# A change to a kernel

A Trainium2 kernel in raw Bass. Each change is traced through the code before it is run; then its result is given, and at the end why.

## The inputs

The reference program's inputs, by name, type and shape:

~~~text
x: float32 [3125, 160]
src: int32 [103125]
dst: int32 [103125]
edge_attr_4: float32 [103125, 4]
edge_attr_64: float32 [103125, 64]
node_vec1: float32 [3125, 1]
L0_gnn_lin1_ws: float32 [64, 64]
L0_gnn_lin1_wv: float32 [32, 32]
L0_gnn_fc_w1: float32 [64, 64]
L0_gnn_fc_w2: float32 [64, 224]
L0_gnn_sc_ws: float32 [64, 96]
L0_gnn_sc_wv: float32 [32, 32]
L0_gnn_lin2_ws: float32 [96, 96]
L0_gnn_lin2_wv: float32 [128, 32]
L1_gnn_W1: float32 [64, 64]
L1_gnn_W2: float32 [32, 64]
L1_gnn_W3: float32 [64, 32]
L1_gnn_W4: float32 [32, 32]
L1_gnn_W5: float32 [32, 32]
L1_gnn_Ws: float32 [64, 64]
L1_gnn_Wv: float32 [32, 32]
~~~

## The kernel

This version passes the check below. Parts that the changes do not touch are left out, as marked.

~~~python
import numpy as np
from contextlib import ExitStack
import concourse.bass as bass
# ... lines 4 to 9 stand in the diff
RMAX = bass.bass_isa.ReduceOp.max
P = 128
N = 3125
E = 103125
NT = -(-N // P)
NPAD = NT * P
S_CH, V_CH = 64, 32
VC = 3 * V_CH
D = S_CH + VC
W_N = 2 * S_CH + 3 * V_CH
S_OUT = 96
PRE = S_OUT + VC
TILES = 7
CHUNKS = ((0, 4), (4, 7))
GROUP = TILES * P
UNROLL = 4
GROUPS = -(-E // GROUP)
ITERS = GROUPS // UNROLL
assert GROUPS == ITERS * UNROLL
E_PAD = GROUPS * GROUP
REAL = -(-E // P) - (GROUPS - 1) * TILES
SHORT = tuple(tuple(u == UNROLL - 1 and REAL <= a for a, b in CHUNKS) for u in range(UNROLL))
TOP, LOW = (0, 1, 4, 5), (2, 3, 6)
HID = len(TOP) * P
HALVES = 2
PAIR = UNROLL // HALVES
WIN = 32
ACC_W = NPAD + WIN
EPS = 1e-5
BLOCKS = 14
MSG = BLOCKS * WIN
# ... lines 41 to 46 left out
ROWS = (S_OUT, D // 2)
PLANES_OF = (((1, 3, 4), tuple(range(PLANES[0]))), (tuple(range(PLANES[1])),) * 2)
BATCH = 5
ROOT_AT = (2, 7, 12, 17)
ROOTS = (0, 18, NT)
# ... lines 52 to 60 stand in the diff
assert LEAD == PERIOD - 1
ROW_TILES = (2, 2)
# ... lines 63 to 66 left out
RAW = TILES + CHUNKS[0][1]
RAW_SLOTS = 4
# ... lines 69 to 71 left out
def build(nc, x, node_vec, x_node, src_idx, src_rows0, src_rows1, src_by_row, node_id, dst_idx, edge_sh, edge_feat, ident, iota, lin_sc, lin_sc_scale,
          fc1, fc2, big0, big0_scale, l1_pair, l1_pair_scale, l1_out, l1_out_scale, out):
    table = [nc.dram_tensor(f"node_table_{l}", (NPAD, D), F32, kind="Internal").ap() for l in range(2)]
# ... lines 75 to 79 left out
    with ctx:
        def sb(name, shape, dt=F32):
            return ctx.enter_context(nc.sbuf_tensor(name, shape, dt))
        def ps(name, shape):
# ... lines 84 to 102 stand in the diff
        span = sb("span", [1, GROUPS])
        place = sb("place", [1, GROUPS])
        place_i = sb("place_i", [1, GROUPS], I32)
        turns_f = sb("turns_f", [1, 1])
        turns_i = sb("turns_i", [1, 3], I32)
# ... lines 108 to 110 left out
        warm = sb("warm", [P, 1])
        ident_sb = sb("ident_sb", [P, P])
# ... lines 113 to 119 stand in the diff
        raw_var = sb("raw_var", [P, RAW, 2])
        raw_k = sb("raw_k", [P, RAW])
# ... lines 122 to 132 left out
        shift = sb("shift", [P, NT])
        sig = sb("sig", [P, 4, S_OUT])
        val = sb("val", [P, 4, D])
        g = sb("g", [P, UNROLL * TILES + 2, D])
# ... lines 137 to 148 stand in the diff
        big0_k = prod[:, 0, :, :].rearrange("p t c -> p (t c)")[:, 0:PLANES[0] * PRE].rearrange("p (m c) -> p m c", c=PRE)
        w_ps = ps("w_ps", [P, 2, 4, 256])
        banks = w_ps[:].rearrange("p h t c -> p (h t c)").rearrange("p (b c) -> p b c", c=512)
        hid_ps = ps("hid_ps", [P, HID])
        sums = ps("sums", [P, 2, 512])
        mixed = ps("mixed", [P, 512])
# ... lines 155 to 160 stand in the diff
        x_in = [sem(f"x_in{b}") for b in range(len(batches))]
        dst_in = sem("dst_in")
# ... lines 163 to 225 left out
        h1_ready = sem("h1_ready")
        h1_by_dve = sem("h1_by_dve")
        scaled = sem("scaled")
        rows1_out = sem("rows1_out")
        added = sem("added")
        weights_ready = sem("weights_ready")
# ... lines 232 to 237 stand in the diff
        pieces = [range(*ends) for ends in PIECES]
        by_dve = [tiles for tiles in pieces if tiles[0] >= BY_ACT]
        thirds = [range(t, min(t + THIRD, NT)) for t in range(0, NT, THIRD)]
# ... lines 241 to 247 stand in the diff
            for t in tiles:
                last = nc.vector.bn_stats(stats[:, t, :], X[:, t, :])
            last.then_inc(stats_done, 1)
            dve.wait_ge(stats_done, n + 1)
            for t in tiles:
                last = nc.vector.bn_aggr(mean_var[:, t, :], stats[:, t, :])
            last.then_inc(var_done, 1)
# ... lines 255 to 526 left out
        def edge_layer(layer):
# ... lines 528 to 533 left out
            gathered = [[sem(L + f"gathered{u}{h}") for h in range(len(CHUNKS))] for u in range(UNROLL)]
            hid_done = sem(L + "hid_done")
            silu_done = sem(L + "silu_done")
            w_done = sem(L + "w_done")
            prod_done = sem(L + "prod_done")
            hot_done = sem(L + "hot_done")
            sel_done = sem(L + "sel_done")
            agg_done = sem(L + "agg_done")
            turn_done = sem(L + "turn_done")
            lin2_done = sem(L + "lin2_done")
            lin2_copied = sem(L + "lin2_copied")
            acc_done = sem(L + "acc_done")
            gather_begun = sem(L + "gather_begun")
# ... lines 547 to 575 stand in the diff
                total = eng.value_load(turns_i[0:1, 2:3], min_val=1, max_val=-(-N // WIN))
                return eng.Fori(0, total)
            def pass_over(eng, r):
                end = eng.snap(GROUPS * r + GROUPS)
                eng.wait_ge(acc_done, end)
                eng.sem_inc(pass_left, 1)
# ... lines 582 to 602 left out
            def slot(p, u, j):
                if u == UNROLL - 1 and j >= CHUNKS[1][0] and 0 <= p < ROW_TILES[layer]:
                    n = j - CHUNKS[1][0]
                    return (UNROLL * TILES - 3 + 2 * n) if p == 0 else (UNROLL * TILES - 2 + n)
                return u * TILES + j
            def by_row_at(p, u, j):
                return j == TILES - 1 and u == UNROLL - 1 and 0 <= p < ROW_TILES[layer]
# ... lines 610 to 619 left out
            def begin_rows(eng, i, f, e, again):
                if again:
                    eng.wait_ge(prod_done if own_weights else agg_done, eng.snap((2 if own_weights else 1) * UNROLL * f))
                eng.wait_ge(by_row_in[layer][i], eng.snap(16 * e + 16))
                eng.sem_inc(pass_left, 1)
            def sync(sp):
# ... lines 626 to 628 left out
                with passes(sp) as r:
                    q = sp.snap(ITERS * r)
                    sp.wait_ge((rows_out, rows1_out)[layer], 16 * (len(HEAD_PIECES), len(pieces))[layer])
                    sp.sem_inc(pass_left, 1)
# ... lines 633 to 635 left out
                    with sp.Fori(1, PERIODS) as k:
                        e = sp.snap(PERIODS * r + k)
                        for part in range(PERIOD):
                            it = sp.snap(PERIOD * k + part)
# ... lines 640 to 646 stand in the diff
                                sp.dma_start(g[:, 0:RAW, :].rearrange("p t c -> p (t c)"), first_rows).then_inc(first_landed, 16)
                                sp.wait_ge(first_landed, sp.snap(16 * r + 16))
                                sp.sem_inc(first_back, 1)
# ... lines 650 to 656 left out
                    sp.wait_ge(named_in[layer], end)
                    rows_end(sp, 0, r)
            def rows_end(eng, i, r):
                eng.wait_ge(by_row_in[layer][i], eng.snap(16 * PERIODS * r + 16 * (PERIODS + 1)))
                eng.sem_inc(pass_left, 1)
            def sync_turn(sp, f, it, part, e, k):
                a, b = sum(PARTS[:part]), sum(PARTS[:part + 1])
                some = a + (b - a) // 4
# ... lines 665 to 671 stand in the diff
                if part == PERIOD - 1:
                    load_by_row(sp, 0, k + 1)
            def more_feat(sp, f, it, h):
                if own_weights:
                    used = sp.snap(UNROLL * f + (h + 1) * PAIR)
                    sp.wait_ge(hid_done, used)
                    if isinstance(it, int):
# ... lines 679 to 687 stand in the diff
                brought = own_weights and u * TILES + CHUNKS[h][1] <= RAW
                if brought and isinstance(it, int) and it == 0:
                    eng.wait_ge(first_ready, u * TILES + CHUNKS[h][1])
                    eng.wait_ge(first_back, eng.snap(pass_of[eng] + 1))
                    return
                turns = eng.snap((ITERS - 1) * pass_of[eng] + it) if SHORT[u][h] or brought else f
                eng.wait_ge(gathered[u][h], ours * turns + (0 if brought else ours))
            def gpsimd(pool):
                def gather(f, it, u):
                    skip = max(0, min(RAW - u * TILES, TILES)) if own_weights and it == 0 else 0
                    if skip == TILES:
                        return
                    if own_weights and it == 1 and u == 0:
                        pool.wait_ge(first_out, 16)
                    if it:
                        used = pool.snap((2 if own_weights else 1) * (UNROLL * f + (u + 1 - UNROLL)))
# ... lines 704 to 719 stand in the diff
                    pool.sem_inc(gather_begun, 1)
                    for it in range(ITERS):
                        f = pool.snap(q + it)
                        for u in range(UNROLL):
                            gather(f, it, u)
                    if own_weights:
                        for h, (a, b) in enumerate(RAW_SETS):
                            pool.wait_ge(raw_in[h], 16 * (b - a))
                        nc.gpsimd.tensor_tensor(pool_sb[:, 1:2], pool_sb[:, 0:1], pool_sb[:, 0:1], ALU.add).then_inc(pool_set, 1)
                        pool.wait_ge(pool_set, pool.snap(r + 2))
                        pool.sem_inc(pool_seen, 1)
                    pass_over(pool, r)
            def scalar(act):
                def silu(f, o, s):
                    act.wait_ge(hid_done, UNROLL * f + (o + 1))
                    if s is None or s >= 2:
                        act.wait_ge(w_done, 2 * UNROLL * f + (2 * o - 2))
                    nc.scalar.activation(hid[:, o % 2, :], hid_ps[:], ACT.Silu,
                                         scale=float(S_CH) ** -0.5).then_inc(silu_done, 1)
# ... lines 739 to 753 stand in the diff
                    part = (p + 1) % PERIOD
                    tile = e if part else e + 1
                    n = part * UNROLL + o
                    shares = SHARES[layer]
# ... lines 758 to 763 left out
                def stage(f, it, o, s, p, e, k):
                    if own_weights:
                        if s == GROUPS - 1:
# ... lines 767 to 781 stand in the diff
                        if s is None or s + 1 < GROUPS:
                            silu(f, o + 1, None if s is None else s + 1)
                    if o % UNROLL == own_weights and (s is None or s >= UNROLL):
                        copy(f, 1 if o >= UNROLL else 0)
                    row_part(f, it, o, s, p, e, k)
                if ROW_TILES[layer] == 2:
                    load_by_row(act, 1, 0)
                with passes(act) as r:
                    stages(act, r, stage, GROUPS + 2)
                    if ROW_TILES[layer] == 2:
                        rows_end(act, 1, r)
            def vector(dve):
                def select(f, it, o, s):
                    if s is None or s >= 2:
                        dve.wait_ge(agg_done, UNROLL * f + (o - 1))
# ... lines 797 to 800 left out
                    nc.vector.tensor_tensor(hot[:, 0:n, :], steps.unsqueeze(1).to_broadcast([P, n, WIN]),
                                            rel[:, at].unsqueeze(2).to_broadcast([P, n, WIN]),
                                            ALU.is_equal).then_inc(hot_done, 1)
                    dve.wait_ge(hot_done, UNROLL * f + (o + 1))
                    nc.vector.tensor_tensor(sel[:, o % 2, 0:n, :].rearrange("p t (k n) -> p t k n", k=4),
# ... lines 806 to 831 stand in the diff
                    b = min(b, tiles_of(s))
                    n = b - a
                    w = w_ps[:, h, 0:n, :]
                    at = [slot(p, u, j) for j in range(a, b)]
# ... lines 836 to 857 left out
                def turn(f, o, s):
                    dve.wait_ge(agg_done, UNROLL * f + (o + 1))
                    if o % UNROLL == 0 and s != 0:
                        dve.wait_ge(lin2_done, f)
                    nc.vector.transpose(turned_all[:, o % UNROLL, 0:planes, :].rearrange("p c n -> p (c n)"),
                                        sums[:, o % 2, 0:width]).then_inc(turn_done, 1)
                def accumulate(f, it, some, end):
                    at = it if end else it - 1
                    bases = [dve.value_load(place_i[0:1, bass.ds(UNROLL * at + o, 1)], min_val=0, max_val=NPAD) for o in some]
                    for o, base in zip(some, bases):
# ... lines 868 to 872 left out
                        nc.vector.tensor_tensor(to, to, lin_out[:, :, o * WIN:(o + 1) * WIN], ALU.add).then_inc(acc_done, 1)
                def stage(f, it, o, s, p, e, k):
                    if s == 0:
                        dve.wait_ge(node_id_in, 16)
                        if own_weights:
                            dve.wait_ge(named_in[layer], 16 * f + 16)
# ... lines 879 to 889 stand in the diff
                            products(f, it, o, 0, s, p, e)
                            if tiles_of(s) == TILES:
                                products(f, it, o, 1, s, p, e)
                            if o == UNROLL - 1 and s != GROUPS - 1:
                                if s == GROUPS - 1 - UNROLL:
                                    dve.wait_ge(named_in[layer], 16 * f + 32)
# ... lines 896 to 904 stand in the diff
                    if o >= UNROLL:
                        if o == UNROLL + 1:
                            accumulate(f, it, range(UNROLL), 1)
                    elif o >= 2 and (s is None or UNROLL <= s < GROUPS - 2):
# ... lines 909 to 915 left out
            def tensor(pe):
# ... lines 917 to 924 left out
                def edge_weights(f, o, h, s):
                    if h == 0:
                        pe.wait_ge(silu_done, UNROLL * f + (o + 1))
                    if s is None or s >= 1:
                        pe.wait_ge(prod_done, 2 * UNROLL * f + (2 * o + h - 1))
                    a, b = CHUNKS[h]
                    for j in range(2):
                        for part, k in ((TOP, 0), (LOW, 1)):
                            if 2 * h + j < len(part) and part[2 * h + j] < tiles_of(s):
                                at = slice(k * S_CH, (k + 1) * S_CH)
                                last = nc.tensor.matmul(w_ps[:, h, part[2 * h + j] - a, 0:W_N],
                                                        hid[at, o % 2, (2 * h + j) * P:(2 * h + j + 1) * P], fc2_sb[at, :],
                                                        tile_position=(k * S_CH, 0), start=True, stop=True)
                    last.then_inc(w_done, 1 if tiles_of(s) == TILES else 2)
                def aggregate(f, it, o, s, p, e):
                    n = tiles_of(s)
# ... lines 941 to 947 stand in the diff
                    for j in range(n):
                        if not own_weights and j in (a for a, b in CHUNKS):
# ... lines 950 to 957 stand in the diff
                        if own_weights:
                            for k in range(4):
                                c, step = PLANE_AT[k]
                                at = slice(k * WIN, (k + 1) * WIN)
                                row = prod[:, o % 2, j, c * WIN:c * WIN + step * width]
                                row = row.rearrange("p (m s n) -> p m s n", s=step, n=WIN)[:, :, 0, :]
                                last = nc.tensor.matmul(sums[at, o % 2, 0:width].rearrange("p (m n) -> p m n", n=WIN),
                                                        sel[:, o % 2, j, at], row,
                                                        tile_position=(0, k * WIN), **first_last)
                        else:
# ... lines 968 to 979 stand in the diff
                    pe.wait_ge(turn_done, UNROLL * f + UNROLL * end)
                    for r in range(2):
                        of = PLANES_OF[layer][r]
                        for m in of:
                            last = nc.tensor.matmul(lin_ps[:, r, :].rearrange("p (u n) -> p u n", n=WIN),
                                                    big[:, m, r * rows_of:(r + 1) * rows_of], turned_all[:, :, m, :],
                                                    start=(m == of[0]), stop=(m == of[-1]))
                    last.then_inc(lin2_done, 1)
                def stage(f, it, o, s, p, e, k):
# ... lines 989 to 1000 stand in the diff
                        if s == 0:
                            hidden(f, 0, 0)
                        if s is None or s < GROUPS:
# ... lines 1004 to 1023 left out
        def tensor_mid(pe):
# ... lines 1025 to 1033 left out
            for m in range(PLANES[1]):
# ... lines 1035 to 1039 left out
                last.then_inc(comp_done, 1)
            pe.wait_ge(comp_copied, PLANES[1])
        def scalar_mid(act):
# ... lines 1043 to 1049 left out
            for t in range(NT):
                gate(t)
            root(act, parts[0], 0, var1_step, root1_done)
            act.wait_ge(norm1_ready, 1)
# ... lines 1054 to 1059 stand in the diff
                nc.scalar.activation(big1_sb[:, m, :], banks[:, m % BANKS, 0:D], ACT.Copy).then_inc(comp_copied, 1)
        def vector_mid(dve):
            n = 0
            for t in range(NT + 2):
# ... lines 1064 to 1078 left out
                if u >= 0:
                    dve.wait_ge(x_ready, u + 1)
                    last = nc.vector.bn_stats(stats[:, u, :], X[:, u, :])
                    if u == parts[n][-1]:
# ... lines 1083 to 1086 left out
                        last.then_inc(var1_step, 1)
                        n += 1
            n = 0
            for i, own in enumerate(by_dve):
# ... lines 1091 to 1094 left out
                for u in own:
                    last = nc.vector.tensor_scalar(H[:, u, :], X[:, u, :], rstd[:, u:u + 1], shift[:, u:u + 1], ALU.mult, ALU.add)
                last.then_inc(scaled, 1)
                dve.wait_ge(scaled, i + 1)
                at = slice(own[0], own[-1] + 1)
                nc.vector.tensor_scalar(H[:, at, :], H[:, at, :], 0.0, None, ALU.max).then_inc(h1_by_dve, 1)
            assert n == len(parts)
            dve.wait_ge(h1_by_dve, len(by_dve))
# ... lines 1103 to 1119 stand in the diff
                    sp.wait_ge(h1_ready, tiles[-1] + 1)
                else:
                    sp.wait_ge(h1_by_dve, by_dve.index(tiles) + 1)
                sp.dma_start(table_v[1][:, at, :], H[:, at, :]).then_inc(rows1_out, 16)
        def tensor_tail(pe):
            for b, tiles in enumerate(thirds):
                if b >= BANKS:
                    pe.wait_ge(y_ready, b - BANKS + 1)
                for t in tiles:
                    for r in range(2):
                        c = (t - tiles[0]) * D + r * ROWS[1]
                        last = nc.tensor.transpose(banks[:, b % BANKS, c:c + ROWS[1]], acc[1][:, r, t * P:(t + 1) * P],
                                                   ident_sb[0:ROWS[1], 0:ROWS[1]])
                last.then_inc(node1_done, 1)
# ... lines 1134 to 1192 left out
    def put(k, at, half, to, weights):
        full[k, at[half], :, to] = weights
# ... lines 1195 to 1198 left out
        a, b, own = (i + 1) % 3, (i + 2) % 3, slice(S_OUT + i, PRE, 3)
# ... lines 1200 to 1233 left out
    to = np.zeros((P, S_ALL + V_ALL), np.float32)
# ... lines 1235 to 1252 left out
def kernel(x, src, dst, edge_attr_4, edge_attr_64, node_vec1, L0_gnn_lin1_ws, L0_gnn_lin1_wv, L0_gnn_fc_w1,
# ... lines 1254 to 1262 left out
    e_src, e_dst, e_sh = pad(src, E_PAD), pad(dst, E_PAD, "edge"), pad(edge_attr_4, E_PAD)
    by_tile = pad(edge_attr_64, E_PAD).reshape(GROUPS, TILES, P, S_CH).transpose(0, 3, 1, 2)
    feat = np.zeros((GROUPS, 2, S_CH, len(TOP), P), np.float32)
    feat[:, 0] = by_tile[:, :, TOP]
    feat[:, 1, :, 0:len(LOW)] = by_tile[:, :, LOW]
    feat = feat.reshape(GROUPS // PAIR, PAIR, P, HID).transpose(0, 2, 1, 3).reshape(GROUPS // PAIR, P, PAIR * HID)
# ... lines 1269 to 1278 left out
    k_v = 64.0 ** -0.5 * 16.0 ** -0.5 * 128.0 ** -0.5
    ks = np.concatenate([_ones(k_s, 64, 96), _ones(k_s * 3.0 ** -0.5, 32, 96)])
# ... lines 1281 to 1288 stand in the diff
        "x": pad(x, NPAD),
# ... lines 1290 to 1297 stand in the diff
        "edge_sh": by_edge(e_sh),
        "edge_feat": np.ascontiguousarray(feat),
        "ident": np.eye(P, dtype=np.float32),
        "iota": np.tile(np.arange(WIN, dtype=np.float32), (P, 1)),
# ... lines 1302 to 1320 left out
~~~

## The check

Each version is built for the chip and then run in the instruction-level simulator with its race detector on. The run must end, and the outputs must be finite and agree with the reference within bounds. A version can fail by a data race, a semaphore race, a deadlock, NaN or inf, wrong values, a read of memory that it has not written, or a refusal by the build. The simulator fills memory that was never written with NaN and refuses most reads of bytes that still belong to an earlier tile.

## Change 1, to the kernel above

~~~diff
--- before.py
+++ after.py
@@ -4,6 +4,7 @@
 from concourse import mybir
 F32 = mybir.dt.float32
 I32 = mybir.dt.int32
+F32R = mybir.dt.float32r
 ALU = mybir.AluOpType
 ACT = mybir.ActivationFunctionType
 AXX = mybir.AxisListType.X
@@ -52,9 +53,14 @@
 BY_ACT = 12
 PIECES = ((0, 2), (BY_ACT, 15), (2, 5), (15, 18), (5, 8), (18, 22), (8, BY_ACT), (22, NT))
 THIRD = 3
-PICKED = ((2,), (0, 2))
-MORE_AT = ((), (0,1,2))
-PICK_ROWS = ((2,), (0, 1, 2))
+PICKED0 = 2
+PICKS = ((0, 6), (1, 5), (1, 6), (2, 6), (3, 5))
+MATCH_OF = (0, 1, 2, 0, 1)
+BANK_OF = (0, 1, 2, 3, 1)
+NP = len(PICKS)
+EARLY = 3
+LAST_OF = [max((k for k in range(i) if MATCH_OF[k] == MATCH_OF[i]), default=max(k for k in range(NP) if MATCH_OF[k] == MATCH_OF[i]) - NP) - i for i in range(NP)]
+PICK_ROWS = (1, NP)
 PERIOD = 3
 LEAD = ITERS % PERIOD
 PERIODS = ITERS // PERIOD
@@ -84,19 +90,29 @@
             return ctx.enter_context(nc.psum_tensor(name, shape, F32))
         def sem(name):
             return ctx.enter_context(nc.semaphore(name))
-        acc0_all = sb("acc0", [P, 2, ACC_W])
+        arena_at = -(-nc.sbuf_base // 32) * 32
+        ARENA = 2 * HID + 2 * TILES * MSG + HALVES * PAIR * HID + 2 * ACC_W
+        arena = sb("arena", [P, ARENA])
+        def arena_part(a, n):
+            assert a + n <= ARENA
+            return arena[:, a:a + n]
+        AT_FEAT = 2 * HID + 2 * TILES * MSG
+        AT_ACC0 = AT_FEAT + HALVES * PAIR * HID
+        work = arena_part(0, AT_FEAT)
+        feat = arena_part(AT_FEAT, HALVES * PAIR * HID).rearrange("p (h c) -> p h c", h=HALVES)
+        acc0_all = arena_part(AT_ACC0, 2 * ACC_W).rearrange("p (r n) -> p r n", r=2)
         acc0 = acc0_all[0:ROWS[0], :, :]
         acc1 = sb("acc1", [P, 2, ACC_W])
         acc = (acc0, acc1[0:ROWS[1], :, :])
         hT = acc1[:, :, 0:NPAD]
         X = sb("X", [P, NT, D])
+        H_at = -(-nc.sbuf_base // 32) * 32
         H = sb("H", [P, NT, D])
         a_col = sb("a_col", [P, NT])
         src = sb("src", [P, GROUPS * TILES], I32)
         dst = sb("dst", [P, GROUPS * TILES], I32)
         rel = sb("rel", [P, GROUPS * TILES])
         sh = sb("sh", [P, GROUPS * TILES, 4])
-        feat = sb("feat", [P, HALVES, PAIR * HID])
         first = sb("first", [P, GROUPS])
         least = sb("least", [P, 2, GROUPS])
         both = sb("both", [P, 2, GROUPS])
@@ -113,7 +129,7 @@
         iota_sb = sb("iota_sb", [P, WIN])
         node_id_sb = sb("node_id_sb", [P, NT])
         by_row = [sb(f"by_row{i}", [1, P], I32) for i in range(2)]
-        named = sb("named", [P, max(map(len, PICK_ROWS)), P], I32)
+        named = sb("named", [P, max(PICK_ROWS), P], I32)
         lin = sb("lin", [P, S_ALL + V_ALL])
         lin_k = sb("lin_k", [P, S_ALL + V_ALL])
         raw_stats = sb("raw_stats", [P, RAW, 6])
@@ -137,12 +153,15 @@
         sel = sb("sel", [P, 2, TILES, 4 * WIN])
         turned_all = sb("turned", [P, UNROLL, PLANES[0], WIN])
         lin_sb = sb("lin_sb", [S_OUT, 2, UNROLL * WIN])
-        work = sb("work", [P, 2 * HID + 2 * TILES * MSG])
         hid = work[:, 0:2 * HID].rearrange("p (b c) -> p b c", b=2)
         prod = work[:, 2 * HID:].rearrange("p (b t c) -> p b t c", b=2, t=TILES)
         by_tile = lambda row: row.rearrange("p (t e) -> p t e", e=P)
-        match = ((by_tile(acc1[:, 1, 0:NPAD]),),
-                 (by_tile(work[:, 0:NPAD]), by_tile(work[:, NPAD:2 * NPAD]), by_tile(acc0_all[:, 0, 0:NPAD])))
+        match0 = by_tile(acc1[:, 1, 0:NPAD])
+        SPLIT = NT * 2 * D
+        assert SPLIT + 2 * NPAD <= ARENA and NPAD <= NT * D
+        split = nc.alloc_sbuf_tensor_at("split", [P, NT, 2 * D], F32R, offset=arena_at)
+        match = [nc.alloc_sbuf_tensor_at(f"match{b}", [P, NT, P], F32R, offset=at)
+                 for b, at in enumerate((arena_at + 4 * SPLIT, arena_at + 4 * (SPLIT + NPAD), H_at))]
         raw = prod[:, 1, :, :].rearrange("p t c -> p (t c)")[:, 0:RAW * (D + 1)].rearrange("p (t c) -> p t c", c=D + 1)
         rawT = work[:, 0:2 * HID].rearrange("p (s c n) -> p s c n", c=2, n=P)
         blank = prod[:, 0, :, :].rearrange("p t c -> p (t c)")[:, 0:HID]
@@ -155,6 +174,10 @@
         hot = mixed[:, 0:TILES * WIN].rearrange("p (t n) -> p t n", n=WIN)
         steps = mixed[:, TILES * WIN:(TILES + 1) * WIN]
         wanted = mixed[:, 512 - P:512]
+        early_named = hid_ps[:, 0:EARLY * P].rearrange("p (i e) -> p i e", e=P)
+        late_named = (hid_ps[:, EARLY * P:HID], wanted)
+        wanted_of = [early_named[:, i, :] for i in range(EARLY)] + list(late_named)
+        assert len(wanted_of) == NP and (EARLY + 1) * P == HID
         BANKS = 4
         CHUNK_N = [slice(c, min(c + 512, NPAD)) for c in range(0, NPAD, 512)]
         batches = [range(b, b + BATCH) for b in range(0, NT, BATCH)]
@@ -232,6 +255,9 @@
         comp_done = sem("comp_done")
         comp_copied = sem("comp_copied")
         node1_done = sem("node1_done")
+        feat_idle = sem("feat_idle")
+        upper_ready = sem("upper_ready")
+        split_ready = sem("split_ready")
         y_ready = sem("y_ready")
         y_out = sem("y_out")
         parts = [range(a, b) for a, b in zip(ROOTS, ROOTS[1:])]
@@ -241,7 +267,7 @@
         def load_feat(sp, chunk, h):
             sp.dma_start(feat[:, h, :], edge_feat[bass.ds(chunk, 1), :, :].rearrange("a p c -> (a p) c")).then_inc(feat_in[h], 16)
         def load_named(sp, layer, it):
-            n = len(PICK_ROWS[layer])
+            n = PICK_ROWS[layer]
             sp.dma_start(named[:, 0:n, :].rearrange("p u e -> p (u e)"),
                          (src_rows0, src_rows1)[layer][bass.ds(it, 1), :].to_broadcast([P, n * P])).then_inc(named_in[layer], 16)
         def spread(dve, tiles, n, stats_done, var_done):
@@ -547,29 +573,22 @@
             pass_left = sem(L + "pass_left")
             named_read = sem(L + "named_read")
             row_landed = [sem(L + f"row_landed{i}") for i in range(2)]
+            named_cast = sem(L + "named_cast")
+            late_cast = sem(L + "late_cast")
             match_done = sem(L + "match_done")
             found = sem(L + "found")
             found_copied = sem(L + "found_copied")
             pass_of = {}
-            more_at, pick_rows = MORE_AT[layer], PICK_ROWS[layer]
-            def picks_of(p):
-                return pick_rows if p in more_at else PICKED[layer]
-            def picks_before(f, p, e):
-                n = len(more_at)
-                return len(PICKED[layer]) * f + (n * e + (n if p < 0 else sum(m < p for m in more_at)) if n else 0)
-            def pick_number(f, p, e, i, nxt=0):
-                if nxt:
-                    f, p, e = f + 1, (p + 1 if p != PERIOD - 1 else 0), (e + 1 if p in (-1, PERIOD - 1) else e)
-                return picks_before(f, p, e) + i
-            def pick_after(o, s, p, ahead):
+            def picks_at(o, s, ahead):
                 u, nxt = (o + ahead) % UNROLL, (o + ahead) // UNROLL
-                then = picks_of((p + 1) % PERIOD if nxt and p >= -1 else p)
-                if not own_weights and u in then and (s is None or s + ahead < GROUPS):
-                    return then.index(u), nxt
-                return None
-            def fetched(p, s, u):
-                return u in picks_of(p) and not (own_weights and s is not None and not UNROLL <= s < GROUPS - UNROLL)
-            found_at = sums[:, 0:1, 256:512] if own_weights else banks
+                if s is not None and s + ahead >= GROUPS:
+                    return []
+                return [(i, nxt) for i in range(NP) if PICKS[i][0] == u]
+            def exists(i, s):
+                return s is None or s < GROUPS and PICKS[i][1] < tiles_of(s)
+            def fetched(s):
+                return s is None or UNROLL <= s < GROUPS - UNROLL
+            found_at = sums[:, 0, 256:256 + D]
             def tiles_of(s):
                 return REAL if s == GROUPS - 1 else TILES
             def passes(eng):
@@ -640,7 +659,7 @@
                             sync_turn(sp, sp.snap(q + it), it, part, e, k)
                     for it in range(PERIOD * PERIODS, ITERS):
                         f = sp.snap(q + it)
-                        more_rows(sp, f, it, it - (ITERS - PERIOD), sp.snap(PERIODS * r + (PERIODS - 1)))
+                        more_rows(sp, f, it)
                         if it == ITERS - 1:
                             if own_weights:
                                 sp.wait_ge(prod_done, sp.snap(2 * UNROLL * f + 3))
@@ -665,7 +684,7 @@
                 if part == 0:
                     begin_rows(sp, 0, f, e, not isinstance(k, int))
                 fetch_rows(sp, mybir.EngineType.SP, 0, a, some)
-                more_rows(sp, f, it, part - LEAD if isinstance(k, int) else (part - LEAD) % PERIOD, e if part == PERIOD - 1 else e - 1)
+                more_rows(sp, f, it)
                 more_feat(sp, f, it, 0)
                 fetch_rows(sp, mybir.EngineType.SP, 0, some, b)
                 more_feat(sp, f, it, 1)
@@ -679,9 +698,8 @@
                         load_feat(sp, (HALVES * it + HALVES + h) % (HALVES * ITERS), h)
                     else:
                         load_feat(sp, sp.snap(HALVES * it + (HALVES + h)), h)
-            def more_rows(sp, f, it, p, e):
-                used = sp.snap(pick_number(f, p, e, 0, 1))
-                sp.wait_ge(named_read, used)
+            def more_rows(sp, f, it):
+                sp.wait_ge(named_read, sp.snap(f + 1))
                 load_named(sp, layer, (it + 1) % ITERS if isinstance(it, int) else sp.snap(it + 1))
             def wait_gathered(eng, f, it, u, h):
                 ours = 16 * (CHUNKS[h][1] - CHUNKS[h][0])
@@ -704,16 +722,21 @@
                         pool.wait_ge(prod_done if own_weights else agg_done, used)
                         pool.sem_inc(gather_begun, 1)
                     p = (it - LEAD) % PERIOD if it >= LEAD else -1
-                    tiles = min(tiles_of(UNROLL * it + u), TILES - fetched(p, UNROLL * it + u, u) - by_row_at(p, u, TILES - 1))
-                    ends = [min(b, tiles) for a, b in CHUNKS]
-                    for j in range(skip, tiles):
-                        h = 0 if j < CHUNKS[0][1] else 1
-                        missing = CHUNKS[h][1] - ends[h] if j == ends[h] - 1 else 0
-                        at = TILES * (UNROLL * it + u) + j
-                        nc.gpsimd.indirect_dma_start(
-                            out=g[:, slot(p, u, j), :], out_offset=None, in_=table[layer],
-                            in_offset=bass.IndirectOffsetOnAxis(ap=src[:, at:at + 1], axis=0),
-                        ).then_inc(gathered[u][h], 16 + 16 * missing)
+                    group = UNROLL * it + u
+                    n = tiles_of(group)
+                    others = {TILES - 1} if by_row_at(p, u, TILES - 1) else set()
+                    if own_weights:
+                        others |= {TILES - 1} if u == PICKED0 and fetched(group) else set()
+                    else:
+                        others |= {j for v, j in PICKS if v == u}
+                    for h, (a, b) in enumerate(CHUNKS):
+                        own = [j for j in range(max(a, skip), min(b, n)) if j not in others]
+                        for j in own:
+                            missing = b - max(a, skip) - len(own) if j == own[-1] else 0
+                            nc.gpsimd.indirect_dma_start(
+                                out=g[:, slot(p, u, j), :], out_offset=None, in_=table[layer],
+                                in_offset=bass.IndirectOffsetOnAxis(ap=src[:, TILES * group + j:TILES * group + j + 1], axis=0),
+                            ).then_inc(gathered[u][h], 16 + 16 * missing)
                 with passes(pool) as r:
                     q = pool.snap(ITERS * r)
                     pool.wait_ge((rows_out, rows1_out)[layer], 16 * (len(HEAD_PIECES), len(pieces))[layer])
@@ -739,15 +762,24 @@
                 def copy(f, end):
                     act.wait_ge(lin2_done, f + end)
                     nc.scalar.activation(lin_out, lin_ps, ACT.Copy).then_inc(lin2_copied, 1)
-                def put(f, p, e, u, i, nxt, first):
-                    act.wait_ge(found, pick_number(f, p, e, i, nxt) + 1)
+                def put(f, first):
+                    act.wait_ge(found, f + 1)
                     if not first:
-                        free = UNROLL * nxt + u + 1 - UNROLL
-                        if own_weights:
-                            act.wait_ge(prod_done, 2 * UNROLL * f + 2 * free)
-                        else:
-                            act.wait_ge(agg_done, UNROLL * f + free)
-                    nc.scalar.activation(g[:, slot(-1, u, TILES - 1), :], found_at[:, i, 0:D], ACT.Copy).then_inc(found_copied, 1)
+                        act.wait_ge(prod_done, 2 * UNROLL * f + 2 * (PICKED0 + 1 - UNROLL))
+                    nc.scalar.activation(g[:, slot(-1, PICKED0, TILES - 1), :], found_at, ACT.Copy).then_inc(found_copied, 1)
+                def cast_early(f, nxt):
+                    act.wait_ge(named_in[layer], 16 * f + (16 * nxt + 16))
+                    if nxt:
+                        act.wait_ge(match_done, NP * f + EARLY)
+                    nc.scalar.activation(early_named, named[:, 0:EARLY, :], ACT.Copy).then_inc(named_cast, 1)
+                def cast_late(f, nxt):
+                    if nxt:
+                        act.wait_ge(match_done, NP * f + NP)
+                    nc.scalar.activation(late_named[0], named[:, EARLY, :], ACT.Copy)
+                    nc.scalar.activation(late_named[1], named[:, EARLY + 1, :], ACT.Copy).then_inc(late_cast, 1)
+                    act.wait_ge(named_cast, f + (nxt + 1))
+                    act.wait_ge(late_cast, f + (nxt + 1))
+                    act.sem_inc(named_read, 1)
                 def row_part(f, it, o, s, p, e, k):
                     if ROW_TILES[layer] < 2 or o >= UNROLL or p < -1 or (p == PERIOD - 1 and s is not None):
                         return
@@ -767,15 +799,19 @@
                             nc.scalar.activation(acc[1][:, 1, :], zero[0:ROWS[1], :].to_broadcast([ROWS[1], ACC_W]),
                                                  ACT.Copy).then_inc(acc1_clear, 1)
                         if o == 1:
-                            if fetched(p, s, 2):
-                                put(f, p, e, 2, 0, 0, s == 1)
+                            if fetched(s):
+                                put(f, s == 1)
                             else:
                                 act.sem_inc(found_copied, 1)
                     else:
                         if s == 0:
-                            put(f, p, e, 0, 0, 0, True)
-                        if pick_after(o, s, p, 1):
-                            put(f, p, e, (o + 1) % UNROLL, *pick_after(o, s, p, 1), s is not None and s + 1 < UNROLL)
+                            cast_early(f, 0)
+                            cast_late(f, 0)
+                        if s is None or s < GROUPS - UNROLL:
+                            if o == 1:
+                                cast_early(f, 1)
+                            if o == 3:
+                                cast_late(f, 1)
                     if own_weights:
                         if s == 0:
                             silu(f, 0, 0)
@@ -806,26 +842,42 @@
                                             hot[:, 0:n, :].unsqueeze(2).to_broadcast([P, n, 4, WIN]),
                                             sh[:, at, :].unsqueeze(3).to_broadcast([P, n, 4, WIN]),
                                             ALU.mult).then_inc(sel_done, 1)
-                def compare(f, p, e, u, i, nxt, fresh):
-                    m = pick_number(f, p, e, i, nxt)
-                    if i == 0:
-                        dve.wait_ge(named_in[layer], 16 * f + (16 * nxt + 16))
-                    if i or not fresh:
-                        dve.wait_ge(match_done, m)
-                    nc.vector.tensor_copy(wanted, named[:, pick_rows.index(u), :]).then_inc(named_read, 1)
-                    dve.wait_ge(named_read, m + 1)
-                    if not fresh:
-                        dve.wait_ge(found, m if own_weights else m - 1)
+                def match_rows(f):
+                    dve.wait_ge(named_in[layer], 16 * f + 32)
+                    dve.wait_ge(match_done, f + 1)
+                    nc.vector.tensor_copy(wanted, named[:, 0, :]).then_inc(named_read, 1)
+                    dve.wait_ge(named_read, f + 2)
+                    dve.wait_ge(found, f + 1)
                     wide = [P, NT, P]
-                    nc.vector.tensor_tensor(match[layer][i], wanted.unsqueeze(1).to_broadcast(wide),
+                    nc.vector.tensor_tensor(match0, wanted.unsqueeze(1).to_broadcast(wide),
                                             node_id_sb[:].unsqueeze(2).to_broadcast(wide),
                                             ALU.is_equal).then_inc(match_done, 1)
+                def compare(f, i, nxt, s):
+                    if not exists(i, s):
+                        dve.sem_inc(match_done, 1)
+                        return
+                    dve.wait_ge(named_cast if i < EARLY else late_cast, f + (nxt + 1))
+                    n = NP * nxt + i + LAST_OF[i] + 1
+                    if not (s is not None and s < UNROLL and n <= 0):
+                        dve.wait_ge(found, NP * f + n)
+                    wide = [P, NT, P]
+                    nc.vector.tensor_tensor(match[MATCH_OF[i]][:], wanted_of[i].unsqueeze(1).to_broadcast(wide),
+                                            node_id_sb[:].unsqueeze(2).to_broadcast(wide),
+                                            ALU.is_equal).then_inc(match_done, 1)
+                def join(f, p, i, nxt, s):
+                    if not exists(i, s):
+                        dve.sem_inc(found_copied, 1)
+                        return
+                    u, j = PICKS[i]
+                    dve.wait_ge(found, NP * f + (NP * nxt + i + 1))
+                    nc.vector.tensor_tensor(g[:, slot(p, u, j), :], banks[:, BANK_OF[i], 0:D], banks[:, BANK_OF[i], D:2 * D],
+                                            ALU.add).then_inc(found_copied, 1)
                 def products(f, it, o, h, s, p, e):
                     u = o % UNROLL
                     dve.wait_ge(w_done, 2 * UNROLL * f + (2 * o + h + 1))
                     wait_gathered(dve, f, it, u, h)
-                    if h and fetched(p, s, u):
-                        dve.wait_ge(found_copied, pick_number(f, p, e, picks_of(p).index(u)) + 1)
+                    if h and u == PICKED0 and fetched(s):
+                        dve.wait_ge(found_copied, f + 1)
                     elif h and by_row_at(p, u, TILES - 1):
                         dve.wait_ge(row_landed[p], 16 * P * e + 16 * P)
                     a, b = CHUNKS[h]
@@ -879,11 +931,24 @@
                             dve.sem_inc(named_read, 1)
                             dve.sem_inc(match_done, 1)
                         else:
-                            compare(f, p, e, PICKED[layer][0], 0, 0, True)
-                    if s is None or s < GROUPS:
+                            for u in range(2):
+                                for i, nxt in picks_at(0, s, u):
+                                    compare(f, i, nxt, s + u)
+                    live = s is None or s < GROUPS
+                    before = None if s is None else s - 1
+                    if live:
                         select(f, it, o, s)
-                        if pick_after(o, s, p, 2):
-                            compare(f, p, e, (o + 2) % UNROLL, *pick_after(o, s, p, 2), s is not None and s + 2 < UNROLL)
+                    if not own_weights:
+                        if s is None or 1 <= s <= GROUPS:
+                            turn(f, o - 1, before)
+                        if s == 0:
+                            for i, nxt in picks_at(o, s, 0):
+                                join(f, p, i, nxt, s)
+                        for i, nxt in picks_at(o, s, 2) if live else []:
+                            compare(f, i, nxt, None if s is None else s + 2)
+                        for i, nxt in picks_at(o, s, 1) if live else []:
+                            join(f, p, i, nxt, None if s is None else s + 1)
+                    if live:
                         if s == GROUPS - 2:
                             accumulate(f, it, range(UNROLL), 0)
                         if own_weights:
@@ -896,9 +961,9 @@
                                     dve.sem_inc(named_read, 1)
                                     dve.sem_inc(match_done, 1)
                                 else:
-                                    compare(f, p, e, 2, 0, 1, False)
-                    if s is None or 1 <= s <= GROUPS:
-                        turn(f, o - 1, None if s is None else s - 1)
+                                    match_rows(f)
+                    if own_weights and (s is None or 1 <= s <= GROUPS):
+                        turn(f, o - 1, before)
                     if s == GROUPS:
                         nc.vector.tensor_scalar(rel[:], rel[:], float(WIN), None, ALU.subtract)
                         nc.vector.tensor_scalar(place[:], place[:], float(WIN), float(NPAD), ALU.add, ALU.min)
@@ -941,7 +1006,7 @@
                     pe.wait_ge(sel_done, UNROLL * f + (o + 1))
                     if s is None or s >= 2:
                         pe.wait_ge(turn_done, UNROLL * f + (o - 1))
-                    if own_weights and o == 0 and fetched(p, s, 2):
+                    if own_weights and o == 0 and fetched(s):
                         pe.wait_ge(found_copied, f + 1)
                     if o % UNROLL == 1 and (s is None or s >= UNROLL):
                         pe.wait_ge(lin2_copied, f)
@@ -950,8 +1015,8 @@
                             wait_gathered(pe, f, it, o, 1 if j else 0)
                         if not own_weights and by_row_at(p, o % UNROLL, j):
                             pe.wait_ge(row_landed[p], 16 * P * e + 16 * P)
-                        if not own_weights and j == TILES - 1 and fetched(p, s, o % UNROLL):
-                            pe.wait_ge(found_copied, pick_number(f, p, e, picks_of(p).index(o % UNROLL)) + 1)
+                        if not own_weights and (o % UNROLL, j) in PICKS:
+                            pe.wait_ge(found_copied, NP * f + (PICKS.index((o % UNROLL, j)) + 1))
                         if own_weights and j in (a for a, b in CHUNKS):
                             pe.wait_ge(prod_done, 2 * UNROLL * f + (2 * o + (1 if j else 0) + 1))
                         first_last = dict(start=(j == 0), stop=(j == n - 1))
@@ -968,12 +1033,20 @@
                             last = nc.tensor.matmul(sums[:, o % 2, 0:D], sel[:, o % 2, j, :],
                                                     g[:, slot(p, o % UNROLL, j), :], **first_last)
                     last.then_inc(agg_done, 1)
-                def find(f, p, e, i, nxt, first=False):
-                    if own_weights and not first:
+                def find0(f, first):
+                    if not first:
                         pe.wait_ge(turn_done, UNROLL * f - 1)
-                    pe.wait_ge(match_done, pick_number(f, p, e, i, nxt) + 1)
+                    pe.wait_ge(match_done, f + 1)
                     for t in range(NT):
-                        last = nc.tensor.matmul(found_at[:, i, 0:D], match[layer][i][:, t, :], H[:, t, :],
+                        last = nc.tensor.matmul(found_at, match0[:, t, :], H[:, t, :], start=(t == 0), stop=(t == NT - 1))
+                    last.then_inc(found, 1)
+                def find(f, i, nxt, s):
+                    if not exists(i, s):
+                        pe.sem_inc(found, 1)
+                        return
+                    pe.wait_ge(match_done, NP * f + (NP * nxt + i + 1))
+                    for t in range(NT):
+                        last = nc.tensor.matmul(banks[:, BANK_OF[i], 0:2 * D], match[MATCH_OF[i]][:, t, :], split[:, t, :],
                                                 start=(t == 0), stop=(t == NT - 1))
                     last.then_inc(found, 1)
                 def lin2(f, end):
@@ -989,12 +1062,14 @@
                     before = None if s is None else s - 1
                     if not own_weights:
                         if s == 0:
-                            find(f, p, e, 0, 0)
-                        if pick_after(o, s, p, 1):
-                            find(f, p, e, *pick_after(o, s, p, 1))
+                            pe.wait_ge(split_ready, 1)
+                            for i, nxt in picks_at(o, s, 0):
+                                find(f, i, nxt, s)
+                        for i, nxt in picks_at(o, s, 1) if s is None or s < GROUPS else []:
+                            find(f, i, nxt, None if s is None else s + 1)
                     elif o == 1:
-                        if fetched(p, s, 2):
-                            find(f, p, e, 0, 0, s == 1)
+                        if fetched(s):
+                            find0(f, s == 1)
                         else:
                             pe.sem_inc(found, 1)
                     if own_weights:
@@ -1054,6 +1129,11 @@
             root(act, parts[1], 1, var1_step, root1_done)
             for u in range(BY_ACT):
                 normalise(u, h1_ready)
+            act.wait_ge(feat_idle, 1)
+            act.wait_ge(h1_ready, BY_ACT)
+            nc.scalar.activation(split[:, 0:BY_ACT, 0:D], H[:, 0:BY_ACT, :], ACT.Copy).then_inc(upper_ready, 1)
+            act.wait_ge(h1_by_dve, len(by_dve))
+            nc.scalar.activation(split[:, BY_ACT:, 0:D], H[:, BY_ACT:, :], ACT.Copy).then_inc(upper_ready, 1)
             nc.scalar.activation(acc[1][:, 0, :], zero[0:ROWS[1], :].to_broadcast([ROWS[1], ACC_W]), ACT.Copy).then_inc(acc1_clear, 1)
             for m in range(PLANES[1]):
                 act.wait_ge(comp_done, m + 1)
@@ -1103,17 +1183,24 @@
             nc.vector.tensor_tensor(X[:, BY_ACT:, :], X[:, BY_ACT:, :], H[:, BY_ACT:, :], ALU.add).then_inc(added, 1)
             dve.wait_ge(h1_ready, BY_ACT)
             nc.vector.tensor_tensor(X[:, 0:BY_ACT, :], X[:, 0:BY_ACT, :], H[:, 0:BY_ACT, :], ALU.add).then_inc(added, 1)
+            for h, at in enumerate((slice(0, BY_ACT), slice(BY_ACT, NT))):
+                dve.wait_ge(upper_ready, h + 1)
+                last = nc.vector.tensor_tensor(split[:, at, D:2 * D], H[:, at, :], split[:, at, 0:D].bitcast(F32), ALU.subtract)
+            last.then_inc(split_ready, 1)
             then = Steps(dve, edge_set)
             windows(then)
             dve.wait_ge(pair_in, 64)
             nc.vector.tensor_tensor(pair[:], pair[:], pair_k[:], ALU.mult)
             nc.vector.tensor_tensor(wout[:], wout[:], wout_k[:], ALU.mult).then_inc(weights_ready, 1)
             dve.wait_ge(acc1_clear, 2)
+            dve.wait_ge(split_ready, 1)
+            dve.wait_ge(rows1_out, 16 * len(pieces))
         def gpsimd_mid(pool):
             for t in range(NT):
                 pool.wait_ge(val_ready, t + 1)
                 nc.gpsimd.tensor_tensor(X[:, t, :], X[:, t, :], val[:, t % BANKS, :], ALU.add).then_inc(x_ready, 1)
         def sync_mid(sp):
+            sp.sem_inc(feat_idle, 1)
             for tiles in pieces:
                 at = slice(tiles[0], tiles[-1] + 1)
                 if tiles[0] < BY_ACT:
@@ -1281,8 +1368,8 @@
     kv = np.concatenate([_ones(k_v, 96, 32), _ones(k_v * 2.0 ** -0.5, 32, 32)])
     c0, c1 = (S_CH + V_CH) ** -0.5, (3.0 / (S_CH + 2 * V_CH)) ** 0.5
     inv3, inv6 = 3.0 ** -0.5, 6.0 ** -0.5
-    by_turn = e_src.reshape(ITERS, UNROLL, TILES, P)[:, :, TILES - 1, :]
-    picked_rows = lambda layer: np.ascontiguousarray(by_turn[:, PICK_ROWS[layer], :].reshape(ITERS, -1))
+    by_turn = e_src.reshape(ITERS, UNROLL, TILES, P)
+    picked_rows = lambda picks: np.ascontiguousarray(np.concatenate([by_turn[:, u, j] for u, j in picks], 1))
     by_turn_last = e_src.reshape(ITERS, UNROLL, TILES, P)[:, UNROLL - 1, TILES - 1, :]
     by_row = np.concatenate([by_turn_last[[LEAD + i + PERIOD * (k % PERIODS) for k in range(PERIODS + 1)]] for i in range(2)])
     arrays = {
@@ -1290,8 +1377,8 @@
         "node_vec": np.ascontiguousarray(pad(node_vec1, NPAD).reshape(NT, P).T),
         "x_node": np.concatenate([pad(x, NPAD), pad(node_vec1, NPAD)], 1),
         "src_idx": by_edge(e_src),
-        "src_rows0": picked_rows(0),
-        "src_rows1": picked_rows(1),
+        "src_rows0": picked_rows([(PICKED0, TILES - 1)]),
+        "src_rows1": picked_rows(PICKS),
         "src_by_row": np.ascontiguousarray(by_row),
         "node_id": np.arange(NPAD, dtype=np.float32).reshape(NT, P).T.copy(),
         "dst_idx": by_edge(e_dst),
~~~

### Trace

1. Hunks in order.
 - F32R is added. PICKS, MATCH_OF, BANK_OF, LAST_OF and EARLY replace the old pick tables.
 - An arena joins `work`, `feat` and `acc0`. `split`, `match[0..1]` are laid over it and `match[2]` over `H`.
 - `named` grows to 5 rows. `wanted_of` is three rows in `hid_ps[:, 0:384]`, one in `hid_ps[:, 384:512]`, one in `mixed[:, 384:512]`.
 - New semaphores: `feat_idle`, `upper_ready`, `split_ready`, `named_cast`, `late_cast`.
 - `more_rows` waits `named_read >= f + 1`. The gather skips picked tiles.
 - ACT gains `cast_early`/`cast_late`. DVE gains `match_rows`, `compare`, `join`, and `turn` moves earlier in layer 1. PE gains `find0` and a split `find`.
 - The mid phase fills `split`. The host builds `src_rows1` from PICKS.

2. Arena space. HID = 512 and MSG = 448, so AT_FEAT = 1024 + 6272 = 7296, AT_ACC0 = 9344, ARENA = 9344 + 6464 = 15808. SPLIT = 25 * 320 = 8000, and 8000 + 6400 = 14400 fits. `match[2]` needs 3200 of H's 4000 words. `split` covers work and feat words 7296 to 7999; the two other matches cover feat and acc0.

3. Does anything still use those bytes? `split` is written by ACT after `feat_idle` and `h1_ready`. SP increments `feat_idle` after layer 0; its final waits on feat loads are among left-out lines. DVE ends the mid phase with waits on `split_ready` and `rows1_out` before `compare` can overwrite H. `split`'s upper half is written by ACT and read by DVE after `upper_ready`; PE waits `split_ready`. Closed as far as printed.

4. Match buffer reuse. LAST_OF = [-2, -2, -5, -3, -3]. Pick 3 waits for found 5f + 1 (pick 0), pick 4 for 5f + 2 (pick 1), next pick 0 for 5f + 4 (pick 3), next pick 1 for 5f + 5, next pick 2 for 5f + 3. Each is the last reader of its buffer. Correct.

5. Result bank reuse. Picks 1 and 4 share bank 1. Find 4 waits for compare 4, issued by DVE at o = 1, after join 1 at o = 0. Next find 1 follows compare 1 at o = 3, after join 4 at o = 2. The Trainium skill gives VectorE a strict FIFO, so the bank is read out first. Find writes 320 columns, within one bank.

6. `g` slots. Join for group o + 1 overwrites what group o - 3 used; the preceding `turn(f, o - 1)` waits `agg_done >= 4f + o`. Pick (3, 5) uses slot 27 for p = 0 or 1 and 26 otherwise, and the gather leaves it out. The gather's missing count restores 16 per tile: group 1, h = 1, has one own tile and missing 2, giving 48. Agreed.

7. `named` reuse. ACT waits both cast semaphores before `act.sem_inc(named_read, 1)`, and SP waits for f + 1. The last turn makes no cast and needs none. Closed.

8. Are the PSUM accesses of the casts ordered by bank? `hid_ps` is 512 fp32, exactly one 2 KiB bank, holding the early rows and `late_named[0]`. At s = 0 ACT runs `cast_early(f, 0)`, which increments `named_cast` to f + 1, and at once `cast_late(f, 0)`, whose `if nxt` skips the only wait ahead of its writes. It issues `activation(late_named[0], named[:, EARLY, :])`, a write to `hid_ps[:, 384:512]`. DVE meanwhile passes `dve.wait_ge(named_cast ..., f + 1)` and issues compare 0, reading `hid_ps[:, 0:128]` broadcast over 25 * 128 = 3200 elements. No wait stands between these two. They touch one bank on the same partitions, on two engines, in an overlapping window.

9. Does a disjoint column range excuse it? The Trainium skill's PSUM page says ScalarE and VectorE on the same bank and quadrant collide even at disjoint columns, and asks for guarding by bank rather than address. It does not.

10. A middle turn. `cast_early(f, 1)` at o = 1 waits `match_done >= 5f + 3`. Pick 3, reading `hid_ps[:, 384:512]`, is compare number 5f + 4, issued by DVE at o = 0. The wait passes before that compare ends, so ACT writes columns 0:384 beside its read. `cast_late(f, 1)` at o = 3 waits 5f + 5, reached at o = 1; next compare 0, issued at o = 2, reads the same bank freely beside it. The guards are right by address and missing by bank.

11. The other late row. `late_named[1]` is `wanted`, in `mixed`, the bank of `hot` and `steps`. DVE's `select` writes `hot` and reads `steps` every group. Previously DVE itself copied `wanted`, so one engine owned the bank; now ACT writes it, and no wait orders `late_cast` against `select`. A second unordered pair.

12. Last group. REAL = 806 - 805 = 1, so pick 4 does not exist in group 115. DVE's `sem_inc(match_done)` comes after `hot_done` waits that cover compare 3. PE's `sem_inc(found)` at s = 114 follows find 3, issued at s = 113. The printed lines show no PE wait for find 3's completion, and the PSUM page warns that a sequencer increment is no completion signal. Join 3's wait for 5f + 4 could then be met by the wrong increment. Parts of the PE stage are left out, so this stays a possibility, and it comes only at the end of a pass.

13. Weighing. Addresses, slots and counts mostly hold. The fault met first is at the first layer 1 stage: ACT writes the `hid_ps` bank as DVE reads it, and the first cast's own increment releases the read. It recurs each turn and in `mixed`. The semaphore hazard of step 12 comes later. The forecast is a PSUM bank conflict reported as a data race; the remaining doubt is whether the detector flags ACT against DVE at disjoint columns.

Verdict before the run: it fails with a data race (chance of passing: 30 in 100).

### Result

The version was refused by the build.

~~~text
AssertionError: tensor_tensor: in0 and in1 cannot both be in PSUM; an instruction reads at most one non-scalar input from PSUM (copy one to SBUF first)
  line 976, in vector: stages(dve, r, stage, GROUPS + 2)
  line 608, in stages: stage(f, it, o, UNROLL * it + o, it - LEAD, e, -1)
  line 946, in stage: join(f, p, i, nxt, s)
  line 873, in join: nc.vector.tensor_tensor(g[:, slot(p, u, j), :], banks[:, BANK_OF[i], 0:D], banks[:, BANK_OF[i], D:2 * D],
~~~

## Trying a fix

The message says that a `tensor_tensor` takes both non-scalar inputs from PSUM. `join` does so: `banks[:, BANK_OF[i], 0:D]` and `banks[:, BANK_OF[i], D:2 * D]` are both views of `w_ps`. The change brought this line in to add the two halves that the wide `find` leaves. A repair can bring one half to SBUF first. The destination row of `g` is already free there, so DVE can copy the lower columns into it, wait for that copy on a semaphore, and add the other half in place. This keeps the 320-column matmul. The other printed additions read at most one PSUM input. Step 12's end-of-pass hazard is mended too: `pe.sem_inc(found, 1)` for absent pick 4 could count before find 3 completes and release join 3, so PE first waits for all earlier finds.

~~~diff
--- before.py
+++ after.py
@@ -576,4 +576,5 @@
             named_cast = sem(L + "named_cast")
             late_cast = sem(L + "late_cast")
+            half_copied = sem(L + "half_copied")
             match_done = sem(L + "match_done")
             found = sem(L + "found")
@@ -867,10 +868,13 @@
                 def join(f, p, i, nxt, s):
                     if not exists(i, s):
+                        dve.sem_inc(half_copied, 1)
                         dve.sem_inc(found_copied, 1)
                         return
                     u, j = PICKS[i]
                     dve.wait_ge(found, NP * f + (NP * nxt + i + 1))
-                    nc.vector.tensor_tensor(g[:, slot(p, u, j), :], banks[:, BANK_OF[i], 0:D], banks[:, BANK_OF[i], D:2 * D],
-                                            ALU.add).then_inc(found_copied, 1)
+                    row = g[:, slot(p, u, j), :]
+                    nc.vector.tensor_copy(row, banks[:, BANK_OF[i], 0:D]).then_inc(half_copied, 1)
+                    dve.wait_ge(half_copied, NP * f + (NP * nxt + i + 1))
+                    nc.vector.tensor_tensor(row, row, banks[:, BANK_OF[i], D:2 * D], ALU.add).then_inc(found_copied, 1)
                 def products(f, it, o, h, s, p, e):
                     u = o % UNROLL
@@ -1043,4 +1047,5 @@
                 def find(f, i, nxt, s):
                     if not exists(i, s):
+                        pe.wait_ge(found, NP * f + (NP * nxt + i))
                         pe.sem_inc(found, 1)
                         return
~~~

The addition now reads one SBUF and one PSUM input, and joins run in pick order, so `half_copied` reaches 5f + 5 each turn, the absent pick included. `found_copied` still rises once per pick. PE's new wait counts only earlier finds and cannot block itself. One more semaphore per layer must fit the 256 on the core, of which some are reserved. The refusal stopped the build before the casts' bank sharing and the F32R views were run, so a hidden second fault remains the main risk. Chance of passing: 62 in 100.

The patched version failed with a data race.

~~~text
PsumBankConflict: PSUM bank conflict (core 0): DVE READ(hid_ps) and the earlier Activation WRITE(hid_ps) both use PSUM bank 4, partitions 0-31, and nothing orders them: the earlier instruction is Activation instruction #1470 and engine DVE is only synchronized with Activation instructions through #1469. Two engines may not access one 2048-byte PSUM bank within the same 32-partition quadrant at the same time, reads included and whether or not their bytes overlap (here partitions 0-127 on Activation and 0-127 on DVE): the bank is one single-ported RAM per partition and the hardware does not arbitrate. On trn2 the NEFF runs to completion and NRT reports TRAINIUM_NC_ERROR_TYPE_PSUM_COLLISION (NRT_EXEC_COMPLETED_WITH_ERR, code 1004), a colliding read can return corrupted data and a colliding Activation or DVE write is mostly dropped; measured for every pairing of a PE write, an Activation read or write and a DVE read or write in one block, clean across quadrants and across banks. Order the two with a semaphore wait, or put them on different banks. (neuron-cc's scheduler fences such pairs,
~~~

### A second try, on top of the first

The first fault is gone: the build now passes `join`, and the run meets the fault that steps 8 and 10 found. The first patch left it alone. In the message Activation #1470 writes `hid_ps`, bank 4, while DVE, ordered only through Activation #1469, reads it. By the code, `cast_early(f, 0)` raises `named_cast` and releases compare 0, and `cast_late` writes columns 384:512 of that bank beside it. The middle turns repeat this, and `late_named[1]` meets DVE's `hot` and `steps` in `mixed`, as step 11 says. The message's tail is cut. A repair can order the accesses by whole banks, or put them on different banks. Since DVE reads all five rows and owns `mixed` in `select`, casting on DVE removes both pairs. All five rows are cast at o = 2, after compare 4 and before the next compare 0.

~~~diff
--- before.py
+++ after.py
@@ -59,5 +59,5 @@
 BANK_OF = (0, 1, 2, 3, 1)
 NP = len(PICKS)
-EARLY = 3
+EARLY = 4
 LAST_OF = [max((k for k in range(i) if MATCH_OF[k] == MATCH_OF[i]), default=max(k for k in range(NP) if MATCH_OF[k] == MATCH_OF[i]) - NP) - i for i in range(NP)]
 PICK_ROWS = (1, NP)
@@ -176,7 +176,6 @@
         wanted = mixed[:, 512 - P:512]
         early_named = hid_ps[:, 0:EARLY * P].rearrange("p (i e) -> p i e", e=P)
-        late_named = (hid_ps[:, EARLY * P:HID], wanted)
-        wanted_of = [early_named[:, i, :] for i in range(EARLY)] + list(late_named)
-        assert len(wanted_of) == NP and (EARLY + 1) * P == HID
+        wanted_of = [early_named[:, i, :] for i in range(EARLY)] + [wanted]
+        assert len(wanted_of) == NP and EARLY * P == HID
         BANKS = 4
         CHUNK_N = [slice(c, min(c + 512, NPAD)) for c in range(0, NPAD, 512)]
@@ -574,6 +573,4 @@
             named_read = sem(L + "named_read")
             row_landed = [sem(L + f"row_landed{i}") for i in range(2)]
-            named_cast = sem(L + "named_cast")
-            late_cast = sem(L + "late_cast")
             half_copied = sem(L + "half_copied")
             match_done = sem(L + "match_done")
@@ -769,17 +766,4 @@
                         act.wait_ge(prod_done, 2 * UNROLL * f + 2 * (PICKED0 + 1 - UNROLL))
                     nc.scalar.activation(g[:, slot(-1, PICKED0, TILES - 1), :], found_at, ACT.Copy).then_inc(found_copied, 1)
-                def cast_early(f, nxt):
-                    act.wait_ge(named_in[layer], 16 * f + (16 * nxt + 16))
-                    if nxt:
-                        act.wait_ge(match_done, NP * f + EARLY)
-                    nc.scalar.activation(early_named, named[:, 0:EARLY, :], ACT.Copy).then_inc(named_cast, 1)
-                def cast_late(f, nxt):
-                    if nxt:
-                        act.wait_ge(match_done, NP * f + NP)
-                    nc.scalar.activation(late_named[0], named[:, EARLY, :], ACT.Copy)
-                    nc.scalar.activation(late_named[1], named[:, EARLY + 1, :], ACT.Copy).then_inc(late_cast, 1)
-                    act.wait_ge(named_cast, f + (nxt + 1))
-                    act.wait_ge(late_cast, f + (nxt + 1))
-                    act.sem_inc(named_read, 1)
                 def row_part(f, it, o, s, p, e, k):
                     if ROW_TILES[layer] < 2 or o >= UNROLL or p < -1 or (p == PERIOD - 1 and s is not None):
@@ -805,13 +789,4 @@
                             else:
                                 act.sem_inc(found_copied, 1)
-                    else:
-                        if s == 0:
-                            cast_early(f, 0)
-                            cast_late(f, 0)
-                        if s is None or s < GROUPS - UNROLL:
-                            if o == 1:
-                                cast_early(f, 1)
-                            if o == 3:
-                                cast_late(f, 1)
                     if own_weights:
                         if s == 0:
@@ -854,9 +829,15 @@
                                             node_id_sb[:].unsqueeze(2).to_broadcast(wide),
                                             ALU.is_equal).then_inc(match_done, 1)
+                def cast_rows(f, nxt):
+                    dve.wait_ge(named_in[layer], 16 * f + (16 * nxt + 16))
+                    if nxt:
+                        dve.wait_ge(match_done, NP * f + NP)
+                    nc.vector.tensor_copy(early_named, named[:, 0:EARLY, :])
+                    nc.vector.tensor_copy(wanted, named[:, EARLY, :]).then_inc(named_read, 1)
                 def compare(f, i, nxt, s):
                     if not exists(i, s):
                         dve.sem_inc(match_done, 1)
                         return
-                    dve.wait_ge(named_cast if i < EARLY else late_cast, f + (nxt + 1))
+                    dve.wait_ge(named_read, f + (nxt + 1))
                     n = NP * nxt + i + LAST_OF[i] + 1
                     if not (s is not None and s < UNROLL and n <= 0):
@@ -936,4 +917,5 @@
                             dve.sem_inc(match_done, 1)
                         else:
+                            cast_rows(f, 0)
                             for u in range(2):
                                 for i, nxt in picks_at(0, s, u):
@@ -949,4 +931,6 @@
                             for i, nxt in picks_at(o, s, 0):
                                 join(f, p, i, nxt, s)
+                        if o == 2 and (s is None or s < GROUPS - UNROLL):
+                            cast_rows(f, 1)
                         for i, nxt in picks_at(o, s, 2) if live else []:
                             compare(f, i, nxt, None if s is None else s + 2)
~~~

DVE now writes and reads both banks, and its queue is in order. `named_read` rises once at s = 0 and once in each of the 28 turns before the last, 29 a pass, matching SP's waits for f + 1. The wait for 5f + 5 matches at o = 2 is already issued for, so it cannot block. Risks are the bank that the left-out `lin_ps` uses, the arena overlays, and a DVE write to `H` near unseen readers. Chance of passing: 66 in 100.

The patched version passed the check.

The run confirms the legal `join` and the DVE-owned casts; neither version was run on a chip. The patch cures the bank fault and adds a copy and a wait to each `join`. It gives up ACT's casting beside DVE's other work, a part of the change. PE's new wait on `found` and the conflict in `mixed` were never tested alone. That the other printed additions are safe rests partly on left-out operands, as in `accumulate`. That no other engine meets DVE in the banks of `hid_ps` and `mixed` in layer 1 rests on left-out lines, such as the place of `lin_ps`, and on the run that passed.

## Why change 1 failed

The rule that decides the refusal is the limit of one non-scalar PSUM input for a VectorE instruction; the Trainium skill's PSUM page gives the same limit. That both halves lie in one bank does not matter. Every existing pick would build the same instruction, so no schedule avoids it. Before the change no such sum existed: `put` on ACT copied one PSUM result to `g`.

The second fault falls under the rule by bank: ScalarE and VectorE may not use one bank and quadrant at the same time, even at disjoint columns. A wait must therefore cover every access of the other engine to the same quadrant of the bank, not only those to the same bytes. Before the change DVE itself wrote `wanted` and read it in the same `compare`, so the casts never brought a second engine to the bank.

On a chip. The build refuses this version, so no program exists and nothing reaches a chip.

The trace in hindsight. Steps 5 and 6 went wrong by omission. They followed `join` for the reuse of its result bank and its `g` slot, but never asked whether its operands were legal. The ordering in step 5 is not at fault: `find` waits on the completion increment of a compare queued behind the join, and the patched version keeps that.

Steps 8 to 10 were right about `hid_ps`: once `join` could be built, the first run stopped on the first pair that they name, so the detector does flag disjoint columns. Step 11 reasons the same way about `mixed`, but no run reported that pair before the patch removed it.

Step 13 is false where it calls the bank sharing the fault met first, since the build refuses `join` before any run. The verdict was right that the version fails and wrong about how; the data race that it forecast came second. The possible hazard of step 12 was closed for `find` by a wait on `found`, and no run shows whether it was real.

To carry over. When a change adds a VectorE instruction with two tensor inputs, resolve each one to its memory before tracing order: two non-scalar inputs from PSUM are refused, even as two slices of one bank. Then check waits between engines on PSUM by bank and quadrant, not by address.
